# A change to a kernel

A Trainium2 kernel in Tile for eight cores. Each change is traced through the code before it is run; then its result is given, and at the end why.

## The inputs

From the reference program:

~~~python
kernel_name = 'mk_audio_tower_d1_tok_audfeat512_r4_856cc3'
~~~

The reference program's inputs, by name, type and shape, before any split over the cores:

~~~text
x: bfloat16 [16, 750, 128]
L0_tok_weight1: bfloat16 [2, 128]
L0_attn_gamma: bfloat16 [128]
L0_attn_beta: bfloat16 [128]
L0_attn_wq: bfloat16 [128, 128]
L0_attn_bq: bfloat16 [128]
L0_attn_wk: bfloat16 [128, 128]
L0_attn_bk: bfloat16 [128]
L0_attn_wv: bfloat16 [128, 128]
L0_attn_bv: bfloat16 [128]
L0_attn_wp: bfloat16 [128, 128]
L0_attn_bp: bfloat16 [128]
L0_ffn_gate_w: bfloat16 [128, 16]
L0_ffn_gate_b: bfloat16 [16]
L0_ffn_shared_w1: bfloat16 [128, 192]
L0_ffn_shared_b1: bfloat16 [192]
L0_ffn_shared_w2: bfloat16 [96, 128]
L0_ffn_shared_b2: bfloat16 [128]
L0_ffn_shared_act: bfloat16 [5]
L0_ffn_expert_w1: bfloat16 [16, 128, 192]
L0_ffn_expert_b1: bfloat16 [16, 192]
L0_ffn_expert_w2: bfloat16 [16, 96, 128]
L0_ffn_expert_b2: bfloat16 [16, 128]
L0_ffn_expert_act: bfloat16 [16, 5]
~~~

## The kernel

This version passes the check below. Lines that stand in the diff are not repeated here, as marked.

~~~python
import numpy as np
import concourse.bass as bass
import concourse.tile as tile
from concourse import mybir
from concourse.libnrt import get_dma_mask_from_physical, logical_to_physical_core_id, PhysicalAddress
F32 = mybir.dt.float32
F16 = mybir.dt.float16
BF16 = mybir.dt.bfloat16
ALU = mybir.AluOpType
ACT = mybir.ActivationFunctionType
AX = mybir.AxisListType
ET = mybir.EngineType
ALL = ("core_a", "core_b", "hbm")
P = 125
K = 3
L = 375
D = 128
E = 16
I = 96
C = 12
# ... lines 21 to 26 stand in the diff
    nc = tc.nc
    ins = {k: v[tuple(slice(None) for _ in v.shape)] for k, v in ins.items()}
    x, out = ins["x"], outs[0][:, :, :]
    from contextlib import ExitStack
# ... lines 31 to 37 stand in the diff
        def bank(i, shape, dtype=F32):
            v = PS[:, i, :] if dtype == F32 else PS[:, i, :].bitcast(dtype)
            n = int(np.prod(shape[1:]))
            v = v[0 : shape[0], 0:n]
            if len(shape) == 3:
                v = v.rearrange("p (a b) -> p a b", b=shape[2])
            return v
        def ring(r, banks, shape, dtype):
            turn[r] += 1
            return bank(banks[(turn[r] - 1) % len(banks)], shape, dtype)
        def pa_(b, shape, dtype=F32):
            return ring(b, [3 * b, 3 * b + 1, 3 * b + 2], shape, dtype)
        def pw_(shape, dtype=F32):
            return ring(2, [6, 7], shape, dtype)
        xs = [const.tile([P, K, 2, D], BF16, name=f"x{b}") for b in range(2)]
        wtok = const.tile([P, 2, D], BF16, name="wtok")
        xv = [x[b].rearrange("(p k j) d -> p k j d", k=K, j=2) for b in range(2)]
        nc.sync.dma_start(out=xs[0][:], in_=xv[0])
        nc.scalar.dma_start(out=wtok[:], in_=ins["L0_tok_weight1"].flatten().partition_broadcast(P))
        nc.scalar.dma_start(out=xs[1][:], in_=xv[1])
        nc.scalar.preload_act_table_set("natural_log_exp_and_others")
        vrow = const.tile([4, D], BF16, name="vrow")
        for i, n in enumerate(["gamma", "beta", "bq", "bv"]):
            nc.scalar.dma_start(out=vrow[i : i + 1, :], in_=ins["L0_attn_" + n].unsqueeze(0))
        bprow = const.tile([1, D], BF16, name="bprow")
        nc.scalar.dma_start(out=bprow[:], in_=ins["L0_attn_bp"].unsqueeze(0))
        wqkv = const.tile([D, 4, D], BF16, name="wqkv")
        wraw = {n: wqkv[:, i, :] for i, n in enumerate(["wq", "wk", "wv", "wp"])}
        for i, n in enumerate(["wq", "wk", "wv", "wp"]):
            nc.sync.dma_start(out=wraw[n], in_=ins["L0_attn_" + n][:, :])
        w1raw = const.tile([D, E, 2 * I], BF16, name="w1raw")
        w1v = ins["L0_ffn_expert_w1"].rearrange("e d h -> d e h")
        nc.sync.dma_start(out=w1raw[:, 0 : E // 2, :], in_=w1v[:, 0 : E // 2, :])
        act5 = const.tile([17, 5], BF16, name="act5")
        nc.sync.dma_start(out=act5[0:E, :], in_=ins["L0_ffn_expert_act"][:, :])
        nc.sync.dma_start(out=act5[E : E + 1, :], in_=ins["L0_ffn_shared_act"].unsqueeze(0))
        b1pt = const.tile([D, 26], BF16, name="b1pt")
        nc.sync.dma_start(out=b1pt[:, 0:24], in_=ins["L0_ffn_expert_b1"].flatten().rearrange("(p h) -> p h", h=24))
        nc.sync.dma_start(out=b1pt[0:I, 24:26], in_=ins["L0_ffn_shared_b1"].rearrange("(p h) -> p h", h=2))
        nc.sync.dma_start(out=w1raw[:, E // 2 :, :], in_=w1v[:, E // 2 :, :])
        w1sraw = const.tile([D, 2 * I], BF16, name="w1sraw")
        nc.sync.dma_start(out=w1sraw[:], in_=ins["L0_ffn_shared_w1"][:, :])
        gwr = const.tile([D, E], BF16, name="gwr")
        nc.sync.dma_start(out=gwr[:], in_=ins["L0_ffn_gate_w"][:, :])
        gbr = const.tile([1, E], BF16, name="gbr")
        nc.sync.dma_start(out=gbr[:], in_=ins["L0_ffn_gate_b"].unsqueeze(0))
        w2sraw = const.tile([I, D], BF16, name="w2sraw")
        nc.sync.dma_start(out=w2sraw[:], in_=ins["L0_ffn_shared_w2"][:, :])
        b2t = const.tile([17, D], BF16, name="b2t")
        nc.sync.dma_start(out=b2t[0:E], in_=ins["L0_ffn_expert_b2"][:, :])
        nc.sync.dma_start(out=b2t[E : E + 1], in_=ins["L0_ffn_shared_b2"].unsqueeze(0))
# ... lines 89 to 94 stand in the diff
                                pattern=[[-1, D]], channel_multiplier=1)
        idbf = const.tile([D, D], BF16, name="idbf")
        nc.vector.tensor_copy(idbf[:], id32[:])
        id16 = const.tile([D, D], F16, name="id16")
        nc.vector.tensor_copy(id16[:], id32[:])
        ngbf = const.tile([D, D], BF16, name="ngbf")
        nc.vector.memset(ngbf[:], -1.0)
        ones16 = const.tile([1, P], F16, name="ones16")
        nc.vector.memset(ones16[:], 1.0)
        mhalf = const.tile([D, K], F32, name="mhalf")
        nc.vector.memset(mhalf[:], -0.5)
        eps = const.tile([D, 2], F32, name="eps")
        nc.vector.memset(eps[:, 0:1], 1e-5)
        nc.vector.memset(eps[:, 1:2], 1e-3)
        grp = const.tile([D, D], F32, name="grp")
        nc.gpsimd.memset(grp[:], 1.0 / 16.0)
        g3 = grp[:].rearrange("p (g c) -> p g c", c=16)
        nc.gpsimd.affine_select(out=g3, in_=g3, compare_op=ALU.is_ge, fill=0.0, base=0,
                                pattern=[[-16, 8], [0, 16]], channel_multiplier=1)
        nc.gpsimd.affine_select(out=g3, in_=g3, compare_op=ALU.is_ge, fill=0.0, base=15,
                                pattern=[[16, 8], [0, 16]], channel_multiplier=-1)
        mx0 = const.tile([D, D], BF16, name="mx0")
        nc.vector.tensor_copy(mx0[:], idbf[:])
        nc.vector.memset(mx0[0:1, :], -1.0)
# ... lines 119 to 124 stand in the diff
        def a_merge(b):
            eng = nc.vector if b == 0 else nc.gpsimd
            xw = tl(b, "xw", [P, K, 2, D])
            eng.tensor_tensor(xw[:], xs[b][:], wtok[:].unsqueeze(1).to_broadcast([P, K, 2, D]), op=ALU.mult)
            h = tl(b, "h", [P, K, D])
            eng.tensor_tensor(h[:], xw[:, :, 0, :], xw[:, :, 1, :], op=ALU.add)
        def ln_stats(b, i, src):
            st = tl(b, "st" + i, [P, K, 6])
            mv = tl(b, "mv" + i, [P, K, 2])
            for k in range(K):
                nc.vector.bn_stats(st[:, k, :], src[:, k, :])
            for k in range(K):
                nc.vector.bn_aggr(mv[:, k, :], st[:, k, :])
        def ln_rstd(b, i, pool=False):
            mv = T[b]["mv" + i]
            rs = tl(b, "rs" + i, [P, K])
            if pool:
                nc.gpsimd.tensor_scalar(rs[:], mv[:, :, 1], 1e-5, None, op0=ALU.add)
                nc.gpsimd.tensor_tensor(rs[:], rs[:], mhalf[0:P, :], op=ALU.pow)
            else:
                nc.scalar.activation(rs[:], mv[:, :, 1], ACT.Ln, bias=eps[0:P, 0:1])
                nc.scalar.activation(rs[:], rs[:], ACT.Exp, scale=-0.5)
        def ln_apply(b, i, src, dst):
# ... lines 148 to 154 stand in the diff
        def a_stats1(b):
            ln_stats(b, "a", T[b]["h"])
            ln_rstd(b, "a")
        def a_norm1(b):
            hn = tl(b, "hn", [P, K, D])
            ln_apply(b, "a", T[b]["h"], hn)
        def a_trans1(b):
            hn = T[b]["hn"]
            ph = T[b]["ph"] = pa_(b, [D, L])
            for k in range(K):
                nc.tensor.transpose(ph[:, k * P : (k + 1) * P], hn[:, k, :], id32[0:P, 0:P])
        def a_gn1(b):
            ph = T[b]["ph"]
            st = tl(b, "gst", [D, 6])
            nc.vector.bn_stats(st[:], ph[:])
            mv = tl(b, "gmv", [D, 2])
            nc.vector.bn_aggr(mv[:], st[:])
            nc.vector.scalar_tensor_tensor(mv[:, 1:2], mv[:, 0:1], mv[:, 0:1], mv[:, 1:2], op0=ALU.mult, op1=ALU.add)
            pg = T[b]["pg"] = pa_(b, [D, 2])
            nc.tensor.matmul(pg[:], lhsT=grp[:], rhs=mv[:], start=True, stop=True)
        def a_gn2(b):
            gm = tl(b, "gm", [D, 2])
            nc.vector.tensor_copy(gm[:], T[b]["pg"][:])
            var = tl(b, "var", [D, 2])
            nc.vector.scalar_tensor_tensor(var[:, 0:1], gm[:, 0:1], gm[:, 0:1], gm[:, 1:2], op0=ALU.mult, op1=ALU.subtract)
            nc.scalar.activation(var[:, 1:2], var[:, 0:1], ACT.Ln, bias=eps[:, 1:2], scale=-1.0)
            nc.scalar.activation(var[:, 1:2], var[:, 1:2], ACT.Exp, scale=-0.5)
        def a_gn3(b):
            var, gm = T[b]["var"], T[b]["gm"]
            ab = tl(b, "ab", [D, 3])
            nc.vector.tensor_tensor(ab[:, 1:2], var[:, 1:2], ngam[:], op=ALU.mult)
# ... lines 186 to 204 stand in the diff
            for k in range(K):
                nc.tensor.matmul(pR[:, k, :], lhsT=gnT[:, k * P : (k + 1) * P], rhs=id16[:], start=True, stop=True)
        def a_resid2(b):
            R = tl(b, "R", [P, K, D])
            nc.vector.tensor_tensor(R[:], T[b]["pR"][:], T[b]["hb"][:], op=ALU.add)
        def a_scores(b):
            zT, gnT = T[b]["zT"], T[b]["gnT"]
            pS = T[b]["pS"] = []
            for k in range(K):
                pS.append(pa_(b, [P, L]))
                nc.tensor.matmul(pS[k][:], lhsT=zT[:, k * P : (k + 1) * P], rhs=gnT[:], start=True, stop=True)
        def a_max(b, mid=lambda: None):
            zT, gnT, pS = T[b]["zT"], T[b]["gnT"], T[b]["pS"]
            dg = tl(b, "dg", [P, K, P], BF16)
            mx = tl(b, "mx", [P, K])
            pT = T[b]["pT"] = []
            for k in range(K):
# ... lines 222 to 231 stand in the diff
            dg, pT = T[b]["dg"], T[b]["pT"]
            PT = tl(b, "PT", [P, K, L], F16)
            for j in range(K):
                nc.tensor.matmul(pT[j][:], lhsT=ngbf[0:P, 0:P], rhs=dg[:].rearrange("p k q -> p (k q)"),
                                 start=False, stop=True)
                nc.scalar.activation(PT[:, j, :], pT[j][:], ACT.Exp)
        def a_out(b):
            PT, V = T[b]["PT"], T[b]["V"]
            pO = T[b]["pO"] = pa_(b, [P, K, D + 1])
            for k in range(K):
                for j in range(K):
                    nc.tensor.matmul(pO[:, k, :], lhsT=PT[:, j, k * P : (k + 1) * P], rhs=V[:, j, :],
                                     start=(j == 0), stop=(j == K - 1))
        def a_tail(b):
            pO = T[b]["pO"]
            ri = tl(b, "ri", [P, K])
            nc.vector.reciprocal(ri[:], pO[:, :, D])
            yield
            h2 = tl(b, "h2", [P, K, D])
            st = tl(b, "stb", [P, K, 6])
            mv = tl(b, "mvb", [P, K, 2])
            for k in range(K):
                nc.vector.scalar_tensor_tensor(h2[:, k, :], pO[:, k, 0:D], ri[:, k : k + 1], T[b]["R"][:, k, :],
                                               op0=ALU.mult, op1=ALU.add)
                yield
            for k in range(K):
                nc.vector.bn_stats(st[:, k, :], h2[:, k, :])
                yield
            for k in range(K):
                nc.vector.bn_aggr(mv[:, k, :], st[:, k, :])
            ln_rstd(b, "b", pool=(b == 1))
            yield "rstd"
            x2 = tl(b, "x2", [P, K, D], F16)
# ... lines 265 to 271 stand in the diff
                yield
            px = bank(5 * b, [D, K, 128], F16)
# ... lines 274 to 280 stand in the diff
                nc.tensor.matmul(pl[:, k, :], lhsT=x2T[:, k * P : (k + 1) * P], rhs=gwr[:], start=True, stop=False)
                nc.tensor.matmul(pl[:, k, :], lhsT=ones16[:], rhs=gbr[:], start=False, stop=True)
# ... lines 283 to 289 stand in the diff
                nc.vector.max(m8[:, k, :], lg[:, k, :])
            yield
            df = tl(b, "df", [P, 2, K])
            mk = tl(b, "mk", [P, 2, K, E])
            nc.vector.tensor_tensor(df[:, 0, :], m8[:, :, 0], m8[:, :, 1], op=ALU.subtract)
            nc.vector.tensor_tensor(mk[:, 0], lg[:], m8[:, :, 0:1].to_broadcast([P, K, E]), op=ALU.is_ge)
            if b == 0:
                nc.scalar.activation(df[:, 0, :], df[:, 0, :], ACT.Exp, scale=-1.0)
            else:
                nc.scalar.activation(df[:, 0, :], df[:, 0, :], ACT.Tanh, scale=0.5)
            yield
            nc.vector.tensor_tensor(mk[:, 1], lg[:], m8[:, :, 1:2].to_broadcast([P, K, E]), op=ALU.is_ge)
            yield "exp"
            if b == 0:
                nc.vector.tensor_scalar(df[:, 1, :], df[:, 0, :], 1.0, None, op0=ALU.add)
                yield
                nc.vector.reciprocal(df[:, 1, :], df[:, 1, :])
                yield
                nc.vector.tensor_tensor(df[:, 1, :], df[:, 1, :], df[:, 0, :], op=ALU.mult)
                yield
                nc.vector.tensor_scalar(df[:, 0, :], df[:, 1, :], -2.0, 1.0, op0=ALU.mult, op1=ALU.add)
            else:
                nc.vector.tensor_scalar(df[:, 1, :], df[:, 0, :], -0.5, 0.5, op0=ALU.mult, op1=ALU.add)
            yield
            nc.vector.tensor_tensor(mk[:], mk[:], df[:].unsqueeze(3).to_broadcast([P, 2, K, E]), op=ALU.mult)
            yield
            cw = T[b]["cw"]
            nc.vector.tensor_tensor(cw[:, :, 0:E], mk[:, 0], mk[:, 1], op=ALU.add)
            yield
            pc = bank(4 + b, [E + 1, K, 128], F16)
            for k in range(K):
# ... lines 321 to 332 stand in the diff
                if m == mark:
                    return
        scale = float(D) ** -0.5
        vec32 = const.tile([D, 4], F32, name="vec32")
        vecs = const.tile([D, 4], BF16, name="vecs")
        ngam = const.tile([D, 1], F32, name="ngam")
        wT = const.tile([D, 3, D], BF16, name="wT")
        M16 = const.tile([D, D], F16, name="M16")
        W16 = const.tile([D, D], F16, name="W16")
        vb = const.tile([D, 1], F32, name="vb")
        bvp = const.tile([1, D], F16, name="bvp")
        bvb = const.tile([P, 1, D], F32, name="bvb")
        w1 = const.tile([D, C, 2, D], F16, name="w1")
        w1s = const.tile([D, 2, I], F16, name="w1s")
        brow = const.tile([26, D], F16, name="brow")
        sel = const.tile([17, 2, D], F32, name="sel")
        sp = const.tile([17, 2], F32, name="sp")
        a32 = const.tile([17, 5], F32, name="a32")
        abt = const.tile([17, 2], F32, name="abt")
        pe6 = const.tile([17, 7], F32, name="pe6")
        t1 = const.tile([17, 2], F32, name="t1")
        par = const.tile([D, 2, 7], F32, name="par")
        selg = const.tile([17, D], F16, name="selg")
        w2s = const.tile([I, D], F16, name="w2s")
        def w_trans():
# ... lines 358 to 364 stand in the diff
            nc.vector.tensor_copy(vec32[:], pvt[:])
            nc.vector.tensor_copy(vecs[:], pvt[:])
            nc.vector.tensor_scalar(ngam[:], vec32[:, 0:1], -1.0, None, op0=ALU.mult)
# ... lines 368 to 377 stand in the diff
            nc.vector.tensor_scalar(vb[:], pz[:, 0:1], scale, None, op0=ALU.mult)
            pz2 = pw_([D, 512])
            nc.tensor.matmul(pz2[0:1, 0:D], lhsT=vecs[:, 3:4], rhs=wraw["wp"], start=True, stop=True)
            nc.vector.tensor_tensor(bvp[:], pz2[0:1, 0:D], bprow[:], op=ALU.add)
# ... lines 382 to 388 stand in the diff
        w1f = w1raw[:].rearrange("d e h -> d (e h)")
        def w_first(q):
            if q < 7:
# ... lines 392 to 407 stand in the diff
        tiny = 2.0 ** -12
        def p_one():
            raw = a32[:, 3:5]
            nc.vector.tensor_copy(a32[:], act5[:])
            nc.vector.tensor_scalar(abt[:], raw, -1.0, None, op0=ALU.mult)
            nc.vector.tensor_tensor(t1[:, 1:2], a32[:, 0:1], a32[:, 0:1], op=ALU.mult)
            nc.vector.tensor_tensor(abt[:], abt[:], raw, op=ALU.min)
            nc.vector.tensor_scalar(t1[:, 0:1], a32[:, 0:1], 0.0, 2.0 * tiny, op0=ALU.is_ge, op1=ALU.mult)
            nc.scalar.activation(abt[:], abt[:], ACT.Exp)
            nc.scalar.activation(abt[:], abt[:], ACT.Ln, bias=1.0)
            nc.vector.tensor_scalar(t1[:, 1:2], t1[:, 1:2], tiny * tiny, None, op0=ALU.is_ge)
            nc.vector.tensor_scalar(t1[:, 0:1], t1[:, 0:1], tiny, None, op0=ALU.subtract)
            nc.vector.tensor_copy(pe6[:, 6:7], a32[:, 2:3])
            nc.vector.tensor_tensor(pe6[:, 0:1], a32[:, 0:1], t1[:, 0:1], op=ALU.subtract)
        def p_two():
            nc.vector.scalar_tensor_tensor(sp[:], a32[:, 3:5], 0.0, abt[:], op0=ALU.max, op1=ALU.add)
            nc.vector.scalar_tensor_tensor(pe6[:, 0:1], pe6[:, 0:1], t1[:, 1:2], t1[:, 0:1], op0=ALU.mult, op1=ALU.add)
            nc.vector.tensor_scalar(pe6[:, 1:2], sp[:, 0:1], -1.0, None, op0=ALU.mult)
            nc.vector.reciprocal(pe6[:, 5:6], pe6[:, 0:1])
            nc.vector.tensor_copy(pe6[:, 2:3], sp[:, 0:1])
            nc.vector.tensor_tensor(pe6[:, 5:6], pe6[:, 5:6], a32[:, 1:2], op=ALU.mult)
            nc.vector.tensor_tensor(pe6[:, 3:4], a32[:, 2:3], sp[:, 1:2], op=ALU.subtract)
            nc.vector.tensor_tensor(pe6[:, 4:5], a32[:, 2:3], sp[:, 1:2], op=ALU.add)
        def p_three():
# ... lines 432 to 438 stand in the diff
        a_merge(1)
        for b in range(2):
            V = tl(b, "V", [P, K, D + 1], F16)
            nc.gpsimd.memset(V[:, :, D : D + 1], 1.0)
            cw = tl(b, "cw", [P, K, E + 1], F16)
            nc.gpsimd.memset(cw[:, :, E : E + 1], 1.0)
        nc.gpsimd.memset(sel[:], 1.0)
        nc.gpsimd.affine_select(out=sel[:, 0, :], in_=sel[:, 0, :], compare_op=ALU.is_ge, fill=0.0, base=0,
                                pattern=[[1, D]], channel_multiplier=-8)
        nc.gpsimd.affine_select(out=sel[:, 0, :], in_=sel[:, 0, :], compare_op=ALU.is_ge, fill=0.0, base=7,
# ... lines 449 to 459 stand in the diff
        w_trans()
        a_trans1(0)
        w_prod()
        a_gn1(0)
        a_stats1(1)
        w_first(0)
        a_gn2(0)
        w_vec()
        a_norm1(1)
        w_first(1)
        a_gn3(0)
        a_trans1(1)
        p_one()
        w_bias()
        a_z(0)
        a_v(0)
        w_bias2()
        a_gn1(1)
        w_first(2)
        a_scores(0)
        a_gn2(1)
        a_max(0)
        a_gn3(1)
        a_exp(0)
        p_two()
        w_first(3)
        a_z(1)
        a_resid(0)
        a_resid2(0)
        a_out(0)
        w_first(4)
        a_v(1)
        a_scores(1)
        upto(tail[0], "rstd")
        w_first(5)
        w_first(6)
        w_first(7)
        w_rows()
        w_rows2()
        a_max(1, lambda: upto(tail[0], "x2T"))
        a_exp(1)
        upto(tail[0], "logits")
        p_three()
        a_resid(1)
        a_out(1)
        upto(tail[0], "exp")
        a_resid2(1)
        ov = out.rearrange("(r b) (p k) d -> b p r (k d)", b=2, k=K)
        pys = [None, None]
        outt = [None, None]
        def info(u):
            b, q = u
            sh = q == 0
            n, w, s = (I, 1, 1) if sh else (D, 2, 0)
            return b, q, sh, n, w, (lambda j: par[0:n, s, j : j + 1])
        slots = [6, 0, 2]
        nslot = [0]
        def m_fill(u, t):
            b, q, sh, n, w, pr = info(u)
            i0 = slots[nslot[0] % 3]
            nslot[0] += 1
            pt = PS[:, i0 : i0 + 2, :]
            for i in range(w):
                nc.tensor.matmul(pt[0:n, i, 0:L], lhsT=w1s[:, t, :] if sh else w1[:, 2 * (q - 1) + i, t, :],
                                 rhs=T[b]["x2T"][:], start=True, stop=True)
# ... lines 525 to 553 stand in the diff
            b, q, sh, n, w, pr = info(u)
            if sh:
# ... lines 556 to 564 stand in the diff
            sh = q == 0
            n, w = (I, 1) if sh else (D, 2)
            if sh:
                pys[b] = bank(4 + b, [P, K, D])
# ... lines 569 to 575 stand in the diff
                    nc.tensor.matmul(pys[b][:, k, :], lhsT=te[0:n, i, k * P : (k + 1) * P],
                                     rhs=w2s[:] if sh else w2[:, 2 * (q - 1) + i, :],
                                     start=False, stop=(q == NP and i == 1), skip_group_check=True)
            if q < NP:
                return
# ... lines 581 to 634 stand in the diff
~~~

## The check

Each version is built for the chip and then run in the instruction-level simulator with its race detector on. The run must end, and the outputs must be finite and agree with the reference within bounds. A version can fail by a data race, a semaphore race, a deadlock, NaN or inf, wrong values, a read of memory that it has not written, or a refusal by the build. The simulator fills memory that was never written with NaN and refuses most reads of bytes that still belong to an earlier tile. Tile gives a tile its slot at its first write; tiles of one tag take their slots in the order in which the code first writes them, while other ready work may be reordered; a deadlock over slots is found when the kernel is built.

## Change 1, to the kernel above

~~~diff
--- before.py
+++ after.py
@@ -21,6 +21,36 @@
 NP = 6
 PLANB = ()
 LAG = 2
+NB = 7
+ORDER = None
+SECOND = ()
+class Queue:
+    class Engine:
+        def __init__(self, q, name, eng):
+            self.q, self.name_, self.eng = q, name, eng
+        def __getattr__(self, method):
+            fn = getattr(self.eng, method)
+            return lambda *a, **k: self.q.ops.append([(self.name_, fn, a, k)])
+    def __init__(self, nc):
+        self.ops = []
+        for short, name in (("vector", "DVE"), ("scalar", "Activation"), ("tensor", "PE"),
+                            ("gpsimd", "Pool"), ("sync", "SP")):
+            setattr(self, short, Queue.Engine(self, name, getattr(nc, short)))
+    def two(self, first, second):
+        first()
+        second()
+        b, a = self.ops.pop(), self.ops.pop()
+        self.ops.append(a + b)
+    def block(self, fn, reads, writes):
+        self.ops.append([("Pool", fn, (), {"reads": reads, "writes": writes})])
+    def issue(self):
+        for i in ORDER or range(len(self.ops)):
+            alts = self.ops[i]
+            name, fn, a, k = alts[1 if i in SECOND else 0]
+            if "reads" in k:
+                fn()
+            else:
+                fn(*a, **k)
 def input_shard_spec():
     return {"x": (ALL, None, None)}
 def kernel(tc, ins, outs):
@@ -31,7 +61,13 @@
     with ExitStack() as ctx:
         const = ctx.enter_context(tc.sbuf_pool(name="const", bufs=1))
         work = ctx.enter_context(tc.sbuf_pool(name="work", bufs=2))
-        big = ctx.enter_context(tc.sbuf_pool(name="big", bufs=4))
+        rings = {}
+        def bigt(name):
+            r = rings.setdefault(name, [[], 0])
+            if len(r[0]) < NB:
+                r[0].append(const.tile([D, 2, L], F16, name=f"{name}{len(r[0])}"))
+            r[1] += 1
+            return r[0][(r[1] - 1) % NB]
         pool_ps = ctx.enter_context(tc.psum_pool(name="ps", bufs=1))
         PS = pool_ps.tile([D, 8, 512], F32, name="PS")
         turn = [0, 0, 0]
@@ -89,6 +125,7 @@
         w2 = const.tile([D, C, D], BF16, name="w2")
         nc.sync.dma_start(out=w2[:], in_=ins["L0_ffn_expert_w2"].flatten_outer_dims().rearrange("(p c) d -> p c d", c=C))
         ctx.enter_context(tc.manual_schedule(engines={ET.PE, ET.Activation, ET.DVE, ET.Pool}))
+        queue = nc = Queue(tc.nc)
         id32 = const.tile([D, D], F32, name="id32")
         nc.gpsimd.memset(id32[:], 1.0)
         nc.gpsimd.affine_select(out=id32[:], in_=id32[:], compare_op=ALU.is_equal, fill=0.0, base=0,
@@ -119,6 +156,24 @@
         nc.vector.memset(mx0[0:1, 0:1], 0.0)
         nc.vector.memset(b1pt[I:D, 24:26], 0.0)
         T = [{}, {}]
+        def affine(dst, src, scale=None, bias=None, act=True):
+            def on_act():
+                kw = {}
+                if scale is not None:
+                    kw["scale"] = scale
+                if bias is not None:
+                    kw["bias"] = bias
+                nc.scalar.activation(dst, src, ACT.Identity, **kw)
+            def on_dve():
+                if scale is None and bias is None:
+                    nc.vector.tensor_copy(dst, src)
+                elif bias is None:
+                    nc.vector.tensor_scalar(dst, src, scale, None, op0=ALU.mult)
+                elif scale is None:
+                    nc.vector.tensor_scalar(dst, src, bias, None, op0=ALU.add)
+                else:
+                    nc.vector.tensor_scalar(dst, src, scale, bias, op0=ALU.mult, op1=ALU.add)
+            queue.two(*((on_act, on_dve) if act else (on_dve, on_act)))
         def tl(b, name, shape, dtype=F32):
             T[b][name] = const.tile(shape, dtype, name=f"{name}_{b}")
             return T[b][name]
@@ -148,7 +203,7 @@
             mv, rs = T[b]["mv" + i], T[b]["rs" + i]
             nmr = tl(b, "nmr" + i, [P, 1])
             nc.vector.scalar_tensor_tensor(nmr[:], mv[:, 2, 0:1], -1.0, rs[:, 2:3], op0=ALU.mult, op1=ALU.mult)
-            nc.scalar.activation(dst[:, 2, :], src[:, 2, :], ACT.Identity, bias=nmr[:], scale=rs[:, 2:3])
+            affine(dst[:, 2, :], src[:, 2, :], bias=nmr[:], scale=rs[:, 2:3])
             for k in range(2):
                 nc.vector.tensor_scalar(dst[:, k, :], src[:, k, :], mv[:, k, 0:1], rs[:, k : k + 1],
                                         op0=ALU.subtract, op1=ALU.mult)
@@ -186,19 +241,19 @@
             nc.vector.tensor_tensor(ab[:, 0:1], var[:, 1:2], vec32[:, 0:1], op=ALU.mult)
             nc.vector.scalar_tensor_tensor(ab[:, 2:3], gm[:, 0:1], ab[:, 1:2], vec32[:, 1:2], op0=ALU.mult, op1=ALU.add)
             gnT = tl(b, "gnT", [D, L], F16)
-            nc.scalar.activation(gnT[:], T[b]["ph"][:], ACT.Identity, bias=ab[:, 2:3], scale=ab[:, 0:1])
+            affine(gnT[:], T[b]["ph"][:], bias=ab[:, 2:3], scale=ab[:, 0:1])
         def a_z(b):
             gnT = T[b]["gnT"]
             pz = pa_(b, [D, L])
             nc.tensor.matmul(pz[:], lhsT=M16[:], rhs=gnT[:], start=True, stop=True)
             zT = tl(b, "zT", [D, L], F16)
-            nc.scalar.activation(zT[:], pz[:], ACT.Identity, bias=vb[:])
+            affine(zT[:], pz[:], bias=vb[:])
         def a_v(b):
             gnT = T[b]["gnT"]
             pV = pa_(b, [P, K, D])
             for k in range(K):
                 nc.tensor.matmul(pV[:, k, :], lhsT=gnT[:, k * P : (k + 1) * P], rhs=W16[:], start=True, stop=True)
-            nc.scalar.activation(T[b]["V"][:, :, 0:D], pV[:], ACT.Identity)
+            affine(T[b]["V"][:, :, 0:D], pV[:])
         def a_resid(b):
             gnT = T[b]["gnT"]
             pR = T[b]["pR"] = pa_(b, [P, K, D])
@@ -222,10 +277,7 @@
                 if k == 1:
                     mid()
                 nc.vector.tensor_reduce(mx[:, k : k + 1], pS[k][:], axis=AX.X, op=ALU.max)
-                if k == 2:
-                    nc.vector.tensor_scalar(dg[:, k, :], idbf[0:P, 0:P], mx[:, k : k + 1], None, op0=ALU.mult)
-                else:
-                    nc.scalar.activation(dg[:, k, :], idbf[0:P, 0:P], ACT.Copy, scale=mx[:, k : k + 1])
+                affine(dg[:, k, :], idbf[0:P, 0:P], scale=mx[:, k : k + 1], act=(k < 2))
                 pT.append(pa_(b, [P, L]))
                 nc.tensor.matmul(pT[k][:], lhsT=gnT[:, k * P : (k + 1) * P], rhs=zT[:], start=True, stop=False)
         def a_exp(b):
@@ -265,7 +317,7 @@
             rs = T[b]["rsb"]
             nmr = tl(b, "nmrb", [P, 1])
             nc.vector.scalar_tensor_tensor(nmr[:], mv[:, 2, 0:1], -1.0, rs[:, 2:3], op0=ALU.mult, op1=ALU.mult)
-            nc.scalar.activation(x2[:, 2, :], h2[:, 2, :], ACT.Identity, bias=nmr[:], scale=rs[:, 2:3])
+            affine(x2[:, 2, :], h2[:, 2, :], bias=nmr[:], scale=rs[:, 2:3])
             for k in range(2):
                 nc.vector.tensor_scalar(x2[:, k, :], h2[:, k, :], mv[:, k, 0:1], rs[:, k : k + 1],
                                         op0=ALU.subtract, op1=ALU.mult)
@@ -274,7 +326,7 @@
             for k in range(K):
                 nc.tensor.transpose(px[:, k, 0:P], x2[:, k, :], id16[0:P, 0:P])
             x2T = tl(b, "x2T", [D, L], F16)
-            nc.scalar.activation(x2T[:].rearrange("d (k p) -> d k p", k=K), px[:, :, 0:P], ACT.Identity)
+            affine(x2T[:].rearrange("d (k p) -> d k p", k=K), px[:, :, 0:P])
             yield "x2T"
             pl = bank(1 + 4 * b, [P, K, E])
             for k in range(K):
@@ -283,7 +335,7 @@
             nc.gpsimd.memset(x2T[0:1, :], 1.0)
             yield
             lg = tl(b, "lg", [P, K, E])
-            nc.vector.tensor_copy(lg[:], pl[:])
+            affine(lg[:], pl[:], act=False)
             yield "logits"
             m8 = tl(b, "m8", [P, K, 8])
             for k in range(K):
@@ -321,12 +373,12 @@
                 nc.tensor.transpose(pc[:, k, 0:P], cw[:, k, :], id16[0:P, 0:P])
             yield
             cwT = tl(b, "cwT", [E + 1, L], F16)
-            nc.vector.tensor_copy(cwT[:].rearrange("d (k p) -> d k p", k=K), pc[:, :, 0:P])
+            affine(cwT[:].rearrange("d (k p) -> d k p", k=K), pc[:, :, 0:P], act=False)
             yield
             pb = bank(4 + b, [D, L])
             nc.tensor.matmul(pb[:], lhsT=selg[:], rhs=cwT[:], start=True, stop=True)
             cwb = tl(b, "cwb", [D, 1, L], F16)
-            nc.scalar.activation(cwb[:, 0, :], pb[:], ACT.Identity)
+            affine(cwb[:, 0, :], pb[:])
             yield "cwb"
         def upto(g, mark):
             for m in g:
@@ -358,7 +410,7 @@
             pt = pw_([D, 3, D], BF16)
             for i in range(3):
                 nc.tensor.transpose(pt[:, i, :], wqkv[:, i, :], idbf[:])
-            nc.scalar.activation(wT[:], pt[:], ACT.Identity)
+            affine(wT[:], pt[:])
         def w_vec():
             pvt = pw_([D, 4], BF16)
             nc.tensor.transpose(pvt[:], vrow[:], idbf[0:4, 0:4])
@@ -368,10 +420,10 @@
         def w_prod():
             pm = pw_([D, 512])
             nc.tensor.matmul(pm[:, 0:D], lhsT=wT[:, 0, :], rhs=wT[:, 1, :], start=True, stop=True)
-            nc.scalar.activation(M16[:], pm[:, 0:D], ACT.Identity, scale=scale)
+            affine(M16[:], pm[:, 0:D], scale=scale)
             pm2 = pw_([D, 512])
             nc.tensor.matmul(pm2[:, 0:D], lhsT=wT[:, 2, :], rhs=wraw["wp"], start=True, stop=True)
-            nc.scalar.activation(W16[:], pm2[:, 0:D], ACT.Identity)
+            affine(W16[:], pm2[:, 0:D])
         def w_bias():
             pz = pw_([D, 512])
             nc.tensor.matmul(pz[:, 0:1], lhsT=wT[:, 1, :], rhs=vecs[:, 2:3], start=True, stop=True)
@@ -382,7 +434,7 @@
         def w_bias2():
             pz = pw_([D, 512])
             nc.tensor.matmul(pz[0:P, 0:D], lhsT=ones16[:], rhs=bvp[:], start=True, stop=True)
-            nc.scalar.activation(bvb[:, 0, :], pz[0:P, 0:D], ACT.Identity)
+            affine(bvb[:, 0, :], pz[0:P, 0:D])
             for b in range(2):
                 hb = tl(b, "hb", [P, K, D])
                 nc.gpsimd.tensor_tensor(hb[:], T[b]["h"][:], bvb[:].to_broadcast([P, K, D]), op=ALU.add)
@@ -392,16 +444,16 @@
                 n = 480 if q < 6 else 192
                 pw = pw_([D, 512])
                 nc.tensor.matmul(pw[:, 0:n], lhsT=mx0[:], rhs=w1f[:, q * 480 : q * 480 + n], start=True, stop=True)
-                nc.scalar.activation(w1[:, :, :, q * 20 : q * 20 + n // 24].rearrange("d c t p -> d p c t"),
-                                     pw[:, 0:n].rearrange("d (p c t) -> d p c t", c=C, t=2), ACT.Identity)
+                affine(w1[:, :, :, q * 20 : q * 20 + n // 24].rearrange("d c t p -> d p c t"),
+                       pw[:, 0:n].rearrange("d (p c t) -> d p c t", c=C, t=2))
             else:
                 pw = pw_([D, 2 * I])
                 nc.tensor.matmul(pw[:], lhsT=mx0[:], rhs=w1sraw[:], start=True, stop=True)
-                nc.scalar.activation(w1s[:].rearrange("d t i -> d i t"), pw[:].rearrange("d (i t) -> d i t", t=2), ACT.Identity)
+                affine(w1s[:].rearrange("d t i -> d i t"), pw[:].rearrange("d (i t) -> d i t", t=2))
         def w_rows():
             pw = pw_([26, D], BF16)
             nc.tensor.transpose(pw[:], b1pt[:], idbf[:])
-            nc.scalar.activation(brow[:], pw[:], ACT.Identity)
+            affine(brow[:], pw[:])
         def w_rows2():
             nc.sync.dma_start(out=w1[0:1].rearrange("o c t p -> o (c t) p"), in_=brow[0:24, :])
             nc.sync.dma_start(out=w1s[0:1, :, :], in_=brow[24:26, 0:I])
@@ -432,7 +484,7 @@
             pp = pw_([D, 2, 7])
             for s in range(2):
                 nc.tensor.matmul(pp[:, s, :], lhsT=sel[:, s, :], rhs=pe6[:], start=True, stop=True)
-            nc.vector.tensor_copy(par[:], pp[:])
+            affine(par[:], pp[:], act=False)
             nc.vector.tensor_scalar(selg[:], sel[:, 0, :], pe6[:, 5:6], None, op0=ALU.mult)
             nc.vector.tensor_scalar(w2s[:], w2sraw[:], par[0:I, 1, 5:6], None, op0=ALU.mult)
         a_merge(0)
@@ -449,11 +501,14 @@
                                 pattern=[[-1, D]], channel_multiplier=8)
         nc.gpsimd.affine_select(out=sel[:, 1, :], in_=sel[:, 1, :], compare_op=ALU.is_ge, fill=0.0, base=-16,
                                 pattern=[[0, D]], channel_multiplier=1)
-        everys = []
+        everys, cc = [], []
         for b in range(2):
             ev = const.tile([P, 7, K * D // 2], F32, name=f"every{b}")
             nc.gpsimd.memset(ev[:], 0.0)
             everys.append(ev[:].rearrange("p r f -> p (r f)").bitcast(BF16).rearrange("p (r f) -> p r f", r=7))
+        def enter():
+            cc.append(ctx.enter_context(tc.collective(replica_groups=[list(range(8))], shared_outs=everys, sems=2)))
+        queue.block(enter, everys, everys)
         tail = [a_tail(0), a_tail(1)]
         a_stats1(0)
         a_norm1(0)
@@ -525,29 +580,29 @@
             return pt
         def m_ue(u, put):
             b, q, sh, n, w, pr = info(u)
-            ue = big.tile([D, 2, L], F16, name="ue")
+            ue = bigt("ue")
             nc.scalar.activation(ue[0:n, 0:w], put[0:n, 0:w, 0:L], ACT.Identity, bias=pr(6))
             return ue
         def m_ge(u, pgt):
             b, q, sh, n, w, pr = info(u)
             if u not in PLANB:
                 return pgt
-            ge = big.tile([D, 2, L], F16, name="ge")
+            ge = bigt("ge")
             nc.scalar.activation(ge[0:n, 0:w], pgt[0:n, 0:w, 0:L], ACT.Identity)
             return ge
         def m_gc(u, pgt):
             b, q, sh, n, w, pr = info(u)
-            gc = big.tile([D, 2, L], F16, name="gc")
+            gc = bigt("gc")
             nc.vector.tensor_scalar(gc[0:n, 0:w], pgt[0:n, 0:w, 0:L], pr(1), pr(2), op0=ALU.max, op1=ALU.min)
             return gc
         def m_sg(u, gc):
             b, q, sh, n, w, pr = info(u)
-            sg = big.tile([D, 2, L], F16, name="sg")
+            sg = bigt("sg")
             nc.scalar.activation(sg[0:n, 0:w], gc[0:n, 0:w], ACT.Silu, scale=pr(0))
             return sg
         def m_uc(u, ue):
             b, q, sh, n, w, pr = info(u)
-            uc = big.tile([D, 2, L], F16, name="uc")
+            uc = bigt("uc")
             nc.vector.tensor_scalar(uc[0:n, 0:w], ue[0:n, 0:w], pr(3), pr(4), op0=ALU.max, op1=ALU.min)
             return uc
         def m_sw(u, sg):
@@ -556,9 +611,11 @@
                 return sg
             if "cwb" not in T[b]:
                 upto(tail[b], "cwb")
-            sw = big.tile([D, 2, L], F16, name="sw")
-            (nc.vector if u == (1, NP) else nc.gpsimd).tensor_tensor(
-                sw[:], sg[:], T[b]["cwb"][:].to_broadcast([D, 2, L]), op=ALU.mult)
+            sw = bigt("sw")
+            def on(e):
+                return lambda: e.tensor_tensor(sw[:], sg[:], T[b]["cwb"][:].to_broadcast([D, 2, L]), op=ALU.mult)
+            both = (on(nc.gpsimd), on(nc.vector))
+            queue.two(*(both[::-1] if u == (1, NP) else both))
             return sw
         def back(u, sw, uc):
             b, q = u
@@ -569,7 +626,7 @@
                 for k in range(K):
                     nc.tensor.matmul(pys[b][:, k, :], lhsT=T[b]["cwT"][:, k * P : (k + 1) * P], rhs=b2t[:],
                                      start=(k == 0), stop=False, skip_group_check=True)
-            te = big.tile([D, 2, L], F16, name="te")
+            te = bigt("te")
             nc.vector.tensor_tensor(te[0:n, 0:w], sw[0:n, 0:w], uc[0:n, 0:w], op=ALU.mult)
             for i in range(w):
                 for k in range(K):
@@ -581,54 +638,56 @@
             o = const.tile([P, K * D], BF16, name=f"o{b}")
             nc.vector.tensor_tensor(o[:].rearrange("p (k d) -> p k d", d=D), pys[b][:], T[b]["h2"][:], op=ALU.add)
             nc.sync.dma_start(out=ov[b][:, 0, :], in_=o[:])
-            for arm in tc.SwitchCoreId([mybir.EngineType.Pool], n=128):
-                rank = arm.logical % 8
-                if rank == 0:
-                    if b == 0:
-                        cc.wait_entry_barrier(synchronizes=[e for e in everys])
-                    cc.wait_inc(cc.sems[b], 7 * 4, acquire=[everys[b]])
-                    continue
-                ph0 = logical_to_physical_core_id(arm.logical - rank, arm.node_id_4, trn_type="TRN2")
-                pa = PhysicalAddress.from_phys(ph0)
-                mask = get_dma_mask_from_physical(arm.pa.phys, ph0)
-                eng = [e for e in range(16) if mask >> e & 1]
-                sh_ = (rank * 4) % len(eng)
-                eng = (eng[sh_:] + eng[:sh_])[:4]
-                cc.remote_dma(everys[b][:, rank - 1, :], o[:], remote_sem=cc.sems[b],
-                              pid=pa.pnc, routing_id=pa.rid, dma_engine_mask=sum(1 << e for e in eng))
+            def gather():
+                for arm in tc.SwitchCoreId([mybir.EngineType.Pool], n=128):
+                    rank = arm.logical % 8
+                    if rank == 0:
+                        if b == 0:
+                            cc[0].wait_entry_barrier(synchronizes=everys)
+                        cc[0].wait_inc(cc[0].sems[b], 7 * 4, acquire=[everys[b]])
+                        continue
+                    ph0 = logical_to_physical_core_id(arm.logical - rank, arm.node_id_4, trn_type="TRN2")
+                    pa = PhysicalAddress.from_phys(ph0)
+                    mask = get_dma_mask_from_physical(arm.pa.phys, ph0)
+                    eng = [e for e in range(16) if mask >> e & 1]
+                    sh_ = (rank * 4) % len(eng)
+                    eng = (eng[sh_:] + eng[:sh_])[:4]
+                    cc[0].remote_dma(everys[b][:, rank - 1, :], o[:], remote_sem=cc[0].sems[b],
+                                     pid=pa.pnc, routing_id=pa.rid, dma_engine_mask=sum(1 << e for e in eng))
+            queue.block(gather, [o[:]], [everys[b]])
         units = [(b, q) for b in range(2) for q in range(NP + 1)]
-        with tc.collective(replica_groups=[list(range(8))], shared_outs=[e for e in everys], sems=2) as cc:
-            def step(n=1):
-                for _ in range(n):
-                    for g in tail:
-                        next(g, None)
-            live = []
-            pu = m_fill(units[0], 1)
-            pg = m_fill(units[0], 0)
-            ue = m_ue(units[0], pu)
-            pg = m_ge(units[0], pg)
-            for n_, u in enumerate(units):
-                nxt = units[n_ + 1] if n_ + 1 < len(units) else None
-                if u == (0, NP):
-                    for g in tail:
-                        upto(g, None)
-                if nxt:
-                    pu = m_fill(nxt, 1)
-                    pg2 = m_fill(nxt, 0)
-                gc = m_gc(u, pg)
+        def step(n=1):
+            for _ in range(n):
+                for g in tail:
+                    next(g, None)
+        live = []
+        pu = m_fill(units[0], 1)
+        pg = m_fill(units[0], 0)
+        ue = m_ue(units[0], pu)
+        pg = m_ge(units[0], pg)
+        for n_, u in enumerate(units):
+            nxt = units[n_ + 1] if n_ + 1 < len(units) else None
+            if u == (0, NP):
+                for g in tail:
+                    upto(g, None)
+            if nxt:
+                pu = m_fill(nxt, 1)
+                pg2 = m_fill(nxt, 0)
+            gc = m_gc(u, pg)
+            step()
+            ue_u = ue
+            if nxt:
+                ue = m_ue(nxt, pu)
+                pg = m_ge(nxt, pg2)
+            sg = m_sg(u, gc)
+            uc = m_uc(u, ue_u)
+            step()
+            live.append((u, m_sw(u, sg), uc))
+            if len(live) > LAG:
+                back(*live.pop(0))
                 step()
-                ue_u = ue
-                if nxt:
-                    ue = m_ue(nxt, pu)
-                    pg = m_ge(nxt, pg2)
-                sg = m_sg(u, gc)
-                uc = m_uc(u, ue_u)
-                step()
-                live.append((u, m_sw(u, sg), uc))
-                if len(live) > LAG:
-                    back(*live.pop(0))
-                    step()
-            for v in live:
-                back(*v)
-            for b in range(2):
-                nc.sync.dma_start(out=ov[b][:, 1:8, :], in_=everys[b])
+        for v in live:
+            back(*v)
+        for b in range(2):
+            nc.sync.dma_start(out=ov[b][:, 1:8, :], in_=everys[b])
+        queue.issue()
~~~

### Trace

1. Hunks in order, without judgement.
   - Globals `NB`, `ORDER`, `SECOND` and a class `Queue` that records engine calls.
   - The `big` pool (4 buffers per tag) becomes `bigt`, rings of up to 7 `const` tiles `[D, 2, L]` F16 per name.
   - `queue = nc = Queue(tc.nc)` after `tc.manual_schedule`.
   - `affine` records an ACT form and a DVE form. It replaces the copies and affines in the LN, GN, z, V, dg, x2, x2T, lg, cwT, cwb, wT, M16, W16, bvb, w1, w1s, brow and par code.
   - `tc.collective` moves into a recorded block after the `everys` memsets.
   - `m_*` and `back` take tiles from `bigt`; `m_sw` records two engines.
   - The gather switch becomes a recorded block; the unit loop loses its `with`; `queue.issue()` comes last.

2. Does `Queue` capture each call faithfully? `getattr(self.eng, method)` is a bound builder, and the lambda appends `[(name, fn, a, k)]`. Arguments are evaluated at the call, so slices such as `mx[:, k : k + 1]` carry that trip's k. `__getattr__` runs only for missing names, and `q`, `name_` and `eng` are instance attributes, so there is no recursion. Every engine used afterwards (vector, scalar, tensor, gpsimd, sync) has a recorder. `preload_act_table_set` and the input DMAs precede the swap and still issue at once. Inner functions read the kernel's `nc` when called, and all are called after the swap. Capture holds.

3. `two`: `first()` appends one list, `second()` appends another. `b` pops the second and `a` the first, so `a + b` is `[first, second]`. Each branch of `on_act` and `on_dve` makes exactly one call, and each `on(e)` lambda likewise, so the pops never take an earlier op. In `issue`, `ORDER` is None, so `None or range(...)` gives the recorded order; `SECOND` is empty, so `alts[0]` is taken. Only the first form reaches the chip.

4. Which first forms differ from the old instructions?
   - With `act=True` the form is `activation(dst, src, ACT.Identity, ...)` with the same scale and bias as before.
   - In `a_max`, k = 0 and 1 change from `ACT.Copy` with a scale pointer to `ACT.Identity` with that pointer. The Trainium skill states that an activation computes func(scale * in + bias), and without a bias the value is idbf times mx either way. k = 2 has `act=False` and gives `tensor_scalar(..., scale, None, op0=ALU.mult)`, the old line.
   - `lg`, `cwT` and `par` use `act=False` with no scale or bias, hence `tensor_copy` as before.
   - `m_sw`: `both` is (gpsimd, vector), reversed at (1, 6), so the old choice stays. Its operands are SBUF tiles, legal for Pool.

   No operand changes memory, and the values are the same.

5. Deferral moves all instruction issue to the end. Could some Python line now need an effect that has not happened? The views `g3` and `ev[:]...bitcast(BF16)` are now formed before the memset of their tile is issued. The unchanged code does such a thing on an unwritten tile: `pt = pw_([D, 3, D], BF16)` in `w_trans` bitcasts a view of `PS` before the first PSUM write, the transpose that follows it. Views are symbolic, and a slot is needed only at a first write. At issue, the memset of `ev` comes before its later uses, since the order is the recorded one. The tail generators advance while recording, so their interleaving is the same too.

6. Blocks: `issue` calls `fn()` when `"reads" in k`. No recorded engine instruction has such a keyword; only `block` supplies it. `reads` and `writes` are otherwise ignored, which matters only to a reorder, and none occurs. `gather` closes over `b` and `o`, locals of that `back` call, which are not reassigned afterwards. So block 0 keeps b = 0 and block 1 keeps b = 1. `cc[0]` is read at issue time; is it filled? The order is memset every0, memset every1, `enter`, then everything else, with the gathers much later. It is filled.

7. The collective's scope. It used to open just before the first unit and close after the two final DMAs from `everys`. Now it opens after the memsets and closes when `ctx` unwinds, which is after `queue.issue()` returns. `ctx` unwinds last-in first-out: the collective closes first, then `manual_schedule`, then the pools, the same nesting as before. Could a peer's remote write land before rank 0's memset finishes? `enter` follows both memsets and names `everys` as shared outputs, so they precede it as in the old order; the writes between entry and gather touch none of those bytes. No reader or writer of `everys` lies between entry and the gathers.

8. Waits around the gather: rank 0 waits on the entry barrier for b = 0, then `wait_inc(cc[0].sems[b], 7 * 4, ...)`. Seven ranks each send one `remote_dma` on 4 engines, giving 28 increments on the semaphore of that b. Both waits keep their own semaphore, and the threshold and masks are unchanged. Rank 0's Pool blocks in b = 0 until its peers send; their sends depend on their own `o`, not on rank 0's later Pool work. No cycle appears.

9. Ring reuse. For `ue` over 14 units: unit 0 takes `ue0`, unit 6 `ue6`, unit 7 `ue0` again, unit 13 `ue6`. Unit 7's `ue` is recorded while unit 6 is processed. At that point unit 0's `uc`, which read `ue0`, is long recorded, and Tile tracks the write-after-read on the tile. For `sw` and `uc`, `LAG` = 2: an entry leaves `live` at the third append, so at most three are pending and seven tiles suffice. `te0` is rewritten by unit 7 after the matmuls of unit 0. All reuse comes after the old readers in program order, so no queue can wait on an instruction that is behind it.

10. Partly written tiles: the shared units (q = 0) write `[0:96, 0:1]` and read only that region through `n` and `w`; the full read of `sg[:]` in `m_sw` happens only for q > 0, where 128 by 2 was written. Does `te0` from unit 0 leave holes? Unit 7 is (1, 0), also a shared one, and reads the same 96 rows. No unwritten read arises.

11. Space: each ring tile is 2 × 375 × 2 = 1500 bytes, padded to 1504. Six names are used (`ge` never, as `PLANB` is empty), so 6 × 7 × 1504 = 63168 bytes against about 36096. The remaining tiles come to roughly 82 KB per partition (two batches at about 26.8 KB, w1 and w1raw 6144 each, and the rest). That makes about 145 KB against the 208 KiB that the Trainium skill gives as usable, far from the limit. Names such as `te0`, `sg3` and `x0` do not collide.

12. Weighing: the instruction sequence per engine is the earlier one, apart from Copy becoming Identity, the earlier collective entry and deeper rings. The riskiest new access is the collective entered in a recorded block, whose peers write `everys`; it is closed by `queue.block(enter, everys, everys)` standing after both memsets and before every gather. The remaining doubt is how the builder treats a scope opened that early. The forecast is a pass.

Verdict before the run: it passes the check (chance of passing: 87 in 100).

### Result

The version passed the check.

## Why change 1 passed

A near version failed with a data race:

~~~text
concourse.bass_interp.WorkerRaceCondition: Worker process crashed during simulation: 1 (exit code 1)
Worker 1 raised bass_rust.RaceCondition: Multi-core race on every0_185: prior op issued by core 0, current op issued by core 5 (detected on core 0)
WRITE(every0_185) without proper synchronization with prior op WRITE(every0_185) which is core 0 Pool instruction #21, but this WRITE is only synchronized with core 0 Pool instructions through #4.
Prior Instruction I-324 :  PL Memset wait:S[DMAHOSTGEN0_88]>=16 out=[dt.float32@every0_185_set:[[1344, 125], [1, 1344]]] mode=Const constant=0  layer=timed_kernel
[cut]
~~~

From that version to this one:

~~~diff
--- before.py
+++ after.py
@@ -502,9 +502,12 @@
         nc.gpsimd.affine_select(out=sel[:, 1, :], in_=sel[:, 1, :], compare_op=ALU.is_ge, fill=0.0, base=-16,
                                 pattern=[[0, D]], channel_multiplier=1)
-        everys = []
+        everys, cc = [], []
         for b in range(2):
             ev = const.tile([P, 7, K * D // 2], F32, name=f"every{b}")
             nc.gpsimd.memset(ev[:], 0.0)
             everys.append(ev[:].rearrange("p r f -> p (r f)").bitcast(BF16).rearrange("p (r f) -> p r f", r=7))
+        def enter():
+            cc.append(ctx.enter_context(tc.collective(replica_groups=[list(range(8))], shared_outs=everys, sems=2)))
+        queue.block(enter, everys, everys)
         tail = [a_tail(0), a_tail(1)]
         a_stats1(0)
@@ -641,6 +644,6 @@
                     if rank == 0:
                         if b == 0:
-                            cc.wait_entry_barrier(synchronizes=[e for e in everys])
-                        cc.wait_inc(cc.sems[b], 7 * 4, acquire=[everys[b]])
+                            cc[0].wait_entry_barrier(synchronizes=everys)
+                        cc[0].wait_inc(cc[0].sems[b], 7 * 4, acquire=[everys[b]])
                         continue
                     ph0 = logical_to_physical_core_id(arm.logical - rank, arm.node_id_4, trn_type="TRN2")
@@ -650,6 +653,6 @@
                     sh_ = (rank * 4) % len(eng)
                     eng = (eng[sh_:] + eng[:sh_])[:4]
-                    cc.remote_dma(everys[b][:, rank - 1, :], o[:], remote_sem=cc.sems[b],
-                                  pid=pa.pnc, routing_id=pa.rid, dma_engine_mask=sum(1 << e for e in eng))
+                    cc[0].remote_dma(everys[b][:, rank - 1, :], o[:], remote_sem=cc[0].sems[b],
+                                     pid=pa.pnc, routing_id=pa.rid, dma_engine_mask=sum(1 << e for e in eng))
             queue.block(gather, [o[:]], [everys[b]])
         units = [(b, q) for b in range(2) for q in range(NP + 1)]
@@ -688,4 +691,3 @@
         for b in range(2):
             nc.sync.dma_start(out=ov[b][:, 1:8, :], in_=everys[b])
-        with tc.collective(replica_groups=[list(range(8))], shared_outs=[e for e in everys], sems=2) as cc:
-            queue.issue()
+        queue.issue()
~~~

The easiest place to break it was the order of zeroing against the peers' writes. `Queue` defers every engine call to `queue.issue()`, so a collective opened while recording, or wrapped around `queue.issue()`, is entered before `nc.gpsimd.memset(ev[:], 0.0)` is issued.

This version records the entry too. `queue.block(enter, everys, everys)` stands after both memsets, and `issue` replays in recorded order because `ORDER = None`. The entry therefore follows the memsets, as it did in the earlier kernel, where they were issued before `with tc.collective(...)`.

The near version wrote `with tc.collective(...) as cc:` around `queue.issue()`. Its message names a write to `every0_185` issued by core 5 against core 0's Pool instruction #21, the `Memset` I-324. That write was synchronized with core 0's Pool only through #4, so the entry covered too little. Core 5's operation is not printed; it is likely the `remote_dma` into `everys[b][:, rank - 1, :]`.

The rule comes from the message and the two code versions: a peer's write is ordered only after what this core did before the synchronization that the peer relies on. `wait_entry_barrier(synchronizes=everys)` stands in both versions, so that call by itself did not protect the memset. The semaphore total, seven senders times four engines, is unchanged.

On a chip. No chip run of this version is shown, and a pass in the simulator leaves that open.

The trace in hindsight. The forecast was right, and step 7 decided it: the entry follows both memsets in recorded order, with step 6 showing that `cc[0]` is filled before the gathers. The near run confirms that this place was the risk.

Step 8 is false in "Rank 0's Pool blocks in b = 0 until its peers send". `cc[0].wait_inc(...)` without `block_collective=True` executes nothing and holds no engine; core 0's later accesses to `everys[b]`, here the final output DMAs, wait for the 28. The step's finding of no cycle stands. Step 6 is loose in "then everything else": calls recorded earlier, such as those for `id32` and `a_merge`, are issued before the `everys` memsets. Its finding that `cc[0]` is filled before the gathers stands.

The recounts hold: 28 increments, 14 units over rings of 7, and 63168 against 36096 bytes. The remaining space in step 11 is an estimate with lines left out.

The pass settles the doubt in step 12 about a scope opened that early, for the build and simulator.

To carry over. When engine calls become recorded and are replayed later, check that the collective's entry is recorded as well, after the local writes to its shared outputs; a scope opened around the replay precedes those writes.
